# A change to a kernel

A Trainium2 kernel in Tile. Each change is traced through the code before it is run; then its result is given, and at the end why.

## The inputs

From the reference program:

~~~python
kernel_name = 'mk_macaron_d1_jaxref_r4_9d5a06'
~~~

The reference program's inputs, by name, type and shape:

~~~text
L0_attn_x: float32 [4, 1024, 256]
L0_attn_lnq_s: float32 [256]
L0_attn_lnq_b: float32 [256]
L0_attn_Wq: float32 [256, 1024]
L0_attn_bq: float32 [1024]
L0_attn_lnk_s: float32 [256]
L0_attn_lnk_b: float32 [256]
L0_attn_Wk: float32 [256, 1024]
L0_attn_bk: float32 [1024]
L0_attn_lnv_s: float32 [256]
L0_attn_lnv_b: float32 [256]
L0_attn_Wv: float32 [256, 1024]
L0_attn_bv: float32 [1024]
L0_attn_Wo: float32 [1024, 256]
L0_attn_bo: float32 [256]
L0_attn_lnm_s: float32 [256]
L0_attn_lnm_b: float32 [256]
L0_attn_W1: float32 [256, 512]
L0_attn_b1: float32 [512]
L0_attn_W2: float32 [512, 256]
L0_attn_b2: float32 [256]
L0_ffn_gate_W: float32 [256, 8]
L0_ffn_W1: float32 [8, 256, 128]
L0_ffn_b1: float32 [8, 128]
L0_ffn_W2: float32 [8, 128, 256]
L0_ffn_b2: float32 [8, 256]
L0_ffn_Ws1: float32 [256, 128]
L0_ffn_bs1: float32 [128]
L0_ffn_Ws2: float32 [128, 256]
L0_ffn_bs2: float32 [256]
L0_ffn_route_scale: float32 []
~~~

## The kernel

This version passes the check below. Parts that the changes do not touch are left out, as marked.

~~~python
import math
import concourse.bass as bass
import concourse.tile as tile
from concourse import mybir, bass_isa
from concourse.masks import make_identity
F32 = mybir.dt.float32
F16 = mybir.dt.float16
I32 = mybir.dt.int32
AF = mybir.ActivationFunctionType
ALU = mybir.AluOpType
AX = mybir.AxisListType
PSUM = bass.MemoryType.PSUM
P = 128
D = 256
S = 1024
NT = S // P
H = 16
HD = 64
NPAIR = H // 2
E = 8
HID = 128
MH = 512
EPS = 1e-5
CX = 4.0
CXA = 0.125
CQK = 2.0
AQK = CXA * CQK
CV = 256.0
AV = CXA * CV
CWO = 32.0
CW1 = 32.0
CG = 16.0
CW2 = 32.0
NOSYNC = mybir.DependencyInfo(mybir.DependencyClass.NoSync, mybir.DependencyReason.DATA)
ORDER = (8, 0, 1, 2, 3, 4, 5, 6, 7)
GP = ()
LP = ()
BC = 0
KEEP = 1
SPL = 1
OD = 4
TQ = 0
BXF = 1
BWQ = 1
QG = 'sync'
QO = 'sync'
JL = 0.3
BX = 2
AHEAD = 1
KW = 8
FILL = 0.75
JOBS = (0.35, 0.35, 0.35, 0.1)
BLD = 2
BU = 4
BGB = 2
BH = 1
BAT = 2
PR = (0, 200, 50)
XP = 1
AP_ = 1
SY = 3
OY = 0
MY = 0
GELU_C = 0.044715
PN = 1
RB = 1
BWO = 1
PLO = 8
HACT = (0, 0, 1)
NPT = 4
BPT = 3
BPK = 4
LT = 1
LV = 4
class Job:
    def __init__(self, prep, burst, second, after=None, dep=None):
        self.prep, self.burst, self.second = prep, burst, second
        self.after, self.dep, self.done = after, dep, False
class Kernel:
    def __init__(self, tc, a, nb):
        self.tc, self.nc, self.a, self.nb = tc, tc.nc, a, nb
        self.n = 0
        self.fill, self.owed = [], 0.0
        self.jobs, self.job_owed, self.runner, self.idle = [], 0.0, self.run_jobs(), True
        self.behind = None
        self.before, self.since, self.in_gelu = {}, {}, False
        self.held, self.kept = {}, []
        self.paced = []
    def tile(self, pool, shape, dt, tag, **kw):
        self.n += 1
        return pool.tile(shape, dt, tag=tag, name=f"{tag}_{self.n}", **kw)
    def S_(self):
        return self.tile(self.psS, [P, 1024], F32, "S")[:]
    def F_(self):
        return self.tile(self.psF, [P, 512], F32, "F")
    def run(self):
        tc = self.tc
        with tc.tile_pool(name="const", bufs=1) as self.cp, \
             tc.tile_pool(name="main", bufs=1) as self.mp, \
             tc.tile_pool(name="dram", bufs=1, space=bass.MemoryType.DRAM) as self.dp, \
             tc.tile_pool(name="psS", bufs=2, space=PSUM) as self.psS, \
             tc.tile_pool(name="psA", bufs=1, space=PSUM) as self.psA, \
             tc.tile_pool(name="psF", bufs=2, space=PSUM) as self.psF:
            self.x1d = [self.tile(self.dp, [S, D], F32, f"x1d{b}") for b in range(self.nb)]
            self.gd = self.tile(self.dp, [2 * self.nb, E, S], F32, "gd")
            self.av = self.tile(self.psA, [P, 4, P], F32, "av", bufs=2)
            self.xa, self.h, self.ln1, self.unbiased = {}, {}, {}, []
            with tc.tile_pool(name="setup", bufs=3) as self.sp:
# ... lines 109 to 121 left out
            with tc.tile_pool(name="att", bufs=1) as self.ap:
# ... lines 123 to 125 left out
                self.finish_jobs(self.last)
    def push(self, rank, g):
        at = len(self.fill)
        while at and self.fill[at - 1][0] > rank:
            at -= 1
        self.fill.insert(at, (rank, g))
        return g
    def pump(self, budget, job_budget):
        self.owed += budget
        while self.owed > 0 and self.fill:
            self.step()
        self.owed = min(self.owed, 1.0)
        self.job_owed += job_budget
        while self.job_owed > 0 and not (self.idle and not self.jobs):
            self.job_step()
        self.job_owed = min(self.job_owed, 1.0)
    def step(self):
        item = self.fill[0]
        c = next(item[1], None)
        if c is None:
            self.fill.remove(item)
        else:
            self.owed -= c
    def job_step(self):
        self.job_owed -= next(self.runner)
    def run_jobs(self):
        last = None
        def prep_next():
            if self.jobs and (self.jobs[0].dep is None or self.jobs[0].dep.done):
                next(self.jobs[0].prep, None)
        def end():
            nonlocal last
            if last is not None:
                for c in last.after() if last.after else ():
                    yield c
                last.done = True
                last = None
        while True:
# ... lines 164 to 172 left out
            hp = self.tile(self.mp, [P, 2, E + 1, 512], F16, "hp", bufs=BH)
# ... lines 174 to 182 left out
    def late(self, i, name):
        if name is not None:
            self.tc.add_manual_dep(i.ins, name, NOSYNC, reason="order")
    def tabled(self, out, in_, func, **kw):
        i = self.nc.scalar.activation(out, in_, func, **kw).ins
        gelu = func == AF.Gelu
        if gelu != self.in_gelu:
            self.before, self.since, self.in_gelu = self.since, {}, gelu
        for name in [self.since["last"]] if func != AF.Tanh and "last" in self.since else self.before.values():
            self.tc.add_manual_dep(i, name, NOSYNC, reason="table order")
        self.since[i.name if func == AF.Tanh else "last"] = i.name
    def drain(self, g=None):
        while self.fill and (g is None or any(x[1] is g for x in self.fill)):
            self.step()
    def finish_jobs(self, jobs):
        while not all(j.done for j in jobs):
            self.job_step()
    def finish(self, g):
        for _ in g:
            pass
    def split_w(self, src, scale, col, name, width):
        nc = self.nc
        C = src.shape[1]
        if name is None:
            hi = self.tile(self.sp, [P, C, width], F16, "sph", bufs=2)
            lo = self.tile(self.sp, [P, C, width], F16, "spl", bufs=2)
        else:
            hi = self.cp.tile([P, C, width], F16, tag=name + "h", name=name + "h")
            lo = self.cp.tile([P, C, width], F16, tag=name + "l", name=name + "l")
# ... lines 212 to 226 left out
        return hi, lo, go()
    def split_to(self, src, scale, col, dram, at):
        C, width = src.shape[1:]
        hi, lo, g = self.split_w(src, scale, col, None, width)
        yield from g
        for i, t in enumerate((hi, lo)):
            self.nc.sync.dma_start(dram[i, :, at:at + C * width].rearrange("p (c n) -> p c n", c=C), t[:])
    def split_now(self, *args):
        hi, lo, g = self.split_w(*args)
        for _ in g:
            pass
        return hi, lo
    def cols(self, ap, n, name):
        t = self.cp.tile([P, n], F32, tag=name, name=name)
        self.nc.sync.dma_start(t[:], ap.rearrange("(c p) -> p c", p=P), allow_slow_non_contiguous=True)
        return t
    def load_w(self, ap, c, width):
        t = self.tile(self.sp, [P, c, width], F32, "wload")
        self.nc.sync.dma_start(t[:], ap.rearrange("(c p) n -> p c n", p=P))
        return t
    def bias_cols(self, w, bcol, scale, base, name):
        nc = self.nc
        n = base.shape[1]
        out = self.cp.tile([P, n], F32, tag=name, name=name)
        ps = self.av[:, 0, :]
# ... lines 252 to 257 left out
        nc.vector.tensor_tensor(out[:], ps[:, :n], base[:], ALU.add)
        nc.vector.tensor_scalar(out[:], out[:], scale, None, ALU.mult)
        return out
    def row_bcast(self, ap, n, name):
        t = self.cp.tile([P, n], F32, tag=name, name=name)
        self.nc.sync.dma_start(t[:], ap.rearrange("(o n) -> o n", o=1).broadcast_to([P, n]))
        return t
    def setup_ffn(self):
        nc, a, cp = self.nc, self.a, self.cp
        self.ident = cp.tile([P, P], F32, tag="ident", name="ident")
        make_identity(nc, self.ident[:])
        gw = self.tile(self.sp, [P, 2, E], F32, "gwl", bufs=1)
        nc.sync.dma_start(gw[:], a["gW"].rearrange("(c p) n -> p c n", p=P))
        self.rs = self.row_bcast(a["rs"], 1, "rs")
        wf = self.tile(self.sp, [P, E + 1, 512], F32, "wf", bufs=1)
        for kc in range(2):
            nc.sync.dma_start(wf[:, :E, kc * HID:(kc + 1) * HID],
                              a["W1f"][:, kc * P:(kc + 1) * P, :].rearrange("e p h -> p e h"))
            nc.sync.dma_start(wf[:, E, kc * HID:(kc + 1) * HID], a["Ws1"][kc * P:(kc + 1) * P, :])
        self.b1 = cp.tile([P, E + 1], F32, tag="b1f", name="b1f")
        nc.sync.dma_start(self.b1[:, :E], a["b1f"].rearrange("e p -> p e"), allow_slow_non_contiguous=True)
        nc.sync.dma_start(self.b1[:, E:], a["bs1"].rearrange("(p o) -> p o", o=1), allow_slow_non_contiguous=True)
        nc.sync.dma_start(wf[:, :E, 2 * HID:], a["W2f"].rearrange("e p n -> p e n"))
        nc.sync.dma_start(wf[:, E, 2 * HID:], a["Ws2"])
        b2 = self.tile(self.sp, [E + 1, 1, D], F32, "b2f", bufs=1)
        nc.sync.dma_start(b2[:E, 0, :], a["b2f"])
        nc.sync.dma_start(b2[E:E + 1, 0, :], a["bs2"].rearrange("(o n) -> o n", o=1))
        self.gw = self.split_now(gw, CW1, None, "gw", E)
        self.rank = cp.tile([P, NT, E], F32, tag="rank", name="rank")
        nc.gpsimd.iota(self.rank[:], [[0, NT], [-1, E]], base=E, channel_multiplier=0,
                       allow_small_or_imprecise_dtypes=True)
        self.gth = cp.tile([E + 1, S], F16, tag="gth", name="gth")
        self.gtl = cp.tile([E + 1, S], F16, tag="gtl", name="gtl")
        nc.gpsimd.memset(self.gth[:], CG)
        nc.gpsimd.memset(self.gtl[:], 0.0)
        yield 0
        self.wfs = cp.tile([P, E + 1, 2, 512], F16, tag="wfs", name="wfs")
        for e in range(E + 1):
            self.late(nc.scalar.mul(self.wfs[:, e, 0, :], wf[:, e, :], CW1), self.held["hi"])
            nc.vector.scalar_tensor_tensor(self.wfs[:, e, 1, :], wf[:, e, :], CW1, self.wfs[:, e, 0, :],
                                           ALU.mult, ALU.subtract)
        self.b2h = cp.tile([E + 1, D], F16, tag="b2h", name="b2h")
        self.b2l = cp.tile([E + 1, D], F16, tag="b2l", name="b2l")
        nc.scalar.mul(self.b2h[:], b2[:, 0, :], CW2)
        nc.vector.scalar_tensor_tensor(self.b2l[:], b2[:, 0, :], CW2, self.b2h[:], ALU.mult, ALU.subtract)
    def setup_attention(self):
        nc, a, cp = self.nc, self.a, self.cp
        self.mk = cp.tile([1, 2, P], F16, tag="mk", name="mk")
        nc.gpsimd.memset(self.mk[:], 0.0)
        nc.gpsimd.memset(self.mk[:, 0, P - 1:P], -999.0)
        nc.gpsimd.memset(self.mk[:, 1, 0:1], 1.0)
        self.V = []
        for i in range(2):
            t = cp.tile([P, NT, 2, 129], F16, tag=f"V{i}", name=f"V{i}")
            nc.gpsimd.memset(t[:, :, :, 64:65], 1.0)
            self.V.append(t)
        yield 0
        self.wqd = self.tile(self.dp, [NPAIR, P, 3, 2, 2, P], F16, "wqd")
        self.bqkv = []
        for i, n in enumerate("qkv"):
            s = self.cols(a[f"ln{n}_s"], 2, f"ln{n}s")
            bc = self.cols(a[f"ln{n}_b"], 2, f"ln{n}b")
            base = self.cols(a[f"b{n}"], NPAIR, f"b{n}base")
            w = self.load_w(a[f"W{n}"], 2, H * HD)
            bias = self.bias_cols(w, bc, AQK if i < 2 else AV, base, f"bias{n}")
            yield 0
            hi, lo, g = self.split_w(w, CQK if i < 2 else CV, s, None, H * HD)
            yield from g
            for l, t in enumerate((hi, lo)):
                for kc in range(2):
                    nc.sync.dma_start(self.wqd[:, :, i, l, kc].rearrange("c p n -> p c n"),
                                      t[:, kc].rearrange("p (c n) -> p c n", c=NPAIR))
            self.bqkv.append(bias)
        self.wod = self.tile(self.dp, [2, P, 8 * D], F16, "wod")
        w = self.load_w(a["Wo"], 8, D)
        self.bo = self.row_bcast(a["bo"], D, "bo")
        bv = self.tile(self.sp, [P, NPAIR, P], F32, "bvb", bufs=1)
        nc.vector.tensor_copy(bv[:], self.bqkv[2][:].unsqueeze(2).to_broadcast([P, NPAIR, P]))
        ps = self.av[:, 2:4, :].rearrange("p a b -> p (a b)")
        for c in range(NPAIR):
            nc.tensor.matmul(ps, bv[:, c, :], w[:, c, :], start=(c == 0), stop=(c == NPAIR - 1))
        nc.vector.scalar_tensor_tensor(self.bo[:], ps, 1.0 / AV, self.bo[:], ALU.mult, ALU.add)
        yield from self.split_to(w, CWO, None, self.wod, 0)
        s = self.cols(a["lnm_s"], 2, "lnms")
        bc = self.cols(a["lnm_b"], 2, "lnmb")
        base = self.cols(a["b1"], 4, "b1base")
        w = self.load_w(a["W1"], 2, MH)
        self.mb1 = self.bias_cols(w, bc, 1.0, base, "mb1")
        hi, lo, g = self.split_w(w, CW1, s, "mw1", MH)
        yield from g
        self.mw1 = hi, lo
        w = self.load_w(a["W2"], 4, D)
        hi, lo, g = self.split_w(w, CW2, None, "mw2", D)
        yield from g
        self.mw2 = hi, lo
        self.mb2 = self.row_bcast(a["b2"], D, "mb2")
    def stats(self, x, mv, r, twice=False):
        nc = self.nc
        for t in range(4):
            st = self.tile(self.mp, [P, 6], F32, "bst", bufs=2)
            nc.vector.bn_stats(st[:], x[:, t, :])
            nc.vector.bn_aggr(mv[:, t, :], st[:])
            if t % 2:
                yield 0
        k = 2 if twice else 1
        v = self.tile(self.mp, [P, 4, 2], F32, "var", bufs=2)[:, :, :k]
        nc.vector.tensor_scalar(v[:, :, 0], mv[:, :, 1], EPS, None, ALU.add)
        if twice:
            nc.vector.scalar_tensor_tensor(v[:, :, 1], v[:, :, 0], EPS, mv[:, :, 1], ALU.mult, ALU.add)
        o = r[:, :, :k]
        u = self.tile(self.mp, [P, 4, 2], F32, "rsq", bufs=2)[:, :, :k]
        nc.vector.tensor_scalar(o.bitcast(I32), v.bitcast(I32), 1, None, ALU.logical_shift_right)
        nc.vector.tensor_scalar(o.bitcast(I32), o.bitcast(I32), -1, 0x5f3759df, ALU.mult, ALU.add)
        for _ in range(3):
            nc.vector.tensor_tensor(u, o, o, ALU.mult)
            nc.vector.scalar_tensor_tensor(u, u, -0.5, v, ALU.mult, ALU.mult)
            nc.vector.scalar_tensor_tensor(o, u, 1.5, o, ALU.add, ALU.mult)
        nc.vector.tensor_scalar(o[:, :, k - 1], o[:, :, k - 1], CXA if twice else CX, None, ALU.mult)
        yield 0
    def ln_tiles(self, name, bufs=2):
        return (self.tile(self.mp, [P, 4, 2], F32, name + "mv", bufs=bufs),
                self.tile(self.mp, [P, 4, 2], F32, name + "r", bufs=bufs))
    def transposed(self, x, mv, r, xt, dma):
        nc = self.nc
        for g in range(0, 4, 2):
            xn = self.tile(self.mp, [P, 2, D], F32, "ld", bufs=BLD)
            for t in range(2):
                i = g + t
                nc.vector.tensor_scalar(xn[:, t, :], x[:, i, :], mv[:, i, 0:1], r[:, i:i + 1],
                                        ALU.subtract, ALU.mult)
            if dma:
                st = self.tile(self.mp, [P, 2, 2, D], F16, "xs", bufs=2)
# ... lines 390 to 404 left out
    def half_tile(self):
        return self.tile(self.mp, [P, 4, 4, P], F16, "xF", bufs=BXF)
    def mm(self, *args, start, **kw):
        i = self.nc.tensor.matmul(*args, start=start, **kw).ins
        if start and self.behind is not None:
            self.tc.add_manual_dep(i, self.behind, NOSYNC, reason="pace")
    def mm3(self, out, wh, wl, xh, xl, first=True, last=True):
        mm = self.mm
        mm(out, wh, xh, start=first, stop=False)
        mm(out, wh, xl, start=False, stop=False)
        mm(out, wl, xh, start=False, stop=last)
    def router(self, xt, slot, half, burst):
# ... lines 417 to 419 left out
        ps = self.S_() if burst else self.F_()
# ... lines 421 to 425 left out
        def new(tag):
            return self.tile(wk, [P, n, E], F32, tag)[:]
        def new1(tag):
            return self.tile(wk, [P, n], F32, tag)[:]
# ... lines 430 to 460 left out
        for i in range(2):
            nc.vector.tensor_tensor(tops[i], tops[i], den, ALU.mult)
            nc.vector.tensor_tensor(ones[i], ones[i], tops[i].unsqueeze(2).to_broadcast([P, n, E]), ALU.mult)
        nc.vector.tensor_tensor(g, ones[0], ones[1], ALU.add)
        yield 0
        gt = self.tile(wk, [E, 512], F32, "ld", bufs=BLD)
        ps = self.S_() if burst else self.F_()
        for t in range(4):
            last = nc.tensor.transpose(ps[:E, t * P:(t + 1) * P], g[:, t, :], self.ident[:])
        self.held.setdefault("gates", last.ins.name)
        o = slice(half * 512, half * 512 + 512)
        nc.scalar.copy(gt[:], ps[:E, :512])
        getattr(nc, QO).dma_start(self.gd[slot, :, o], gt[:])
        nc.scalar.copy(self.gth[:E, o], gt[:])
        last = nc.vector.tensor_tensor(self.gtl[:E, o], gt[:], self.gth[:E, o], ALU.subtract)
        self.held.setdefault("router", last.ins.name)
        yield 0
    def ffn(self, x, slot, half, burst, after, dep=None):
        nc, wk = self.nc, self.mp
        mm = self.mm
        xt = None
        def prep():
            nonlocal xt
            mv, r = self.ln_tiles("f")
            yield from self.stats(x(), mv, r)
            xt = self.half_tile()
            yield from self.transposed(x(), mv, r[:, :, 0], xt, not burst)
            yield from self.router(xt, slot, half, burst)
        def burst(hp):
            hs = slice(half * 512, half * 512 + 512)
            for i, e in enumerate(ORDER):
                ps = self.F_()
                for kc in range(2):
                    ks = slice(kc * HID, (kc + 1) * HID)
                    self.mm3(ps[:].rearrange("p (t c) -> p t c", t=4), self.wfs[:, e, 0, ks], self.wfs[:, e, 1, ks],
                             xt[:, :, kc, :], xt[:, :, 2 + kc, :], first=(kc == 0), last=(kc == 1))
                u = self.tile(wk, [P, 512], F32, "u", bufs=BU)
                self.tabled(u[:], ps[:], AF.Gelu, bias=self.b1[:, e:e + 1], scale=1.0 / (CX * CW1))
                if e == E:
                    nc.scalar.mul(hp[:, 0, e], u[:], CG)
                    nc.vector.scalar_tensor_tensor(hp[:, 1, e], u[:], CG, hp[:, 0, e], ALU.mult, ALU.subtract)
                    continue
                gb = self.tile(wk, [P, 512], F32, "gb", bufs=BGB)
                getattr(nc, QG).dma_start(gb[:], self.gd[slot, e, hs].unsqueeze(0).broadcast_to([P, 512]))
                (nc.gpsimd if e in GP else nc.vector).tensor_tensor(u[:], u[:], gb[:], ALU.mult)
                nc.scalar.copy(hp[:, 0, e], u[:])
                (nc.gpsimd if e in LP else nc.vector).tensor_tensor(hp[:, 1, e], u[:], hp[:, 0, e], ALU.subtract)
            yield BC
        def second(t, hp):
            acc = self.F_()[:, :D]
            ts = slice(t * P, (t + 1) * P)
            tg = slice(half * 512 + t * P, half * 512 + (t + 1) * P)
            for n, e in enumerate(ORDER):
                wh, wl = self.wfs[:, e, 0, 256:], self.wfs[:, e, 1, 256:]
                self.mm3(acc, hp[:, 0, e, ts], hp[:, 1, e, ts], wh, wl, first=(n == 0), last=False)
                if (n + 1) % SY == 0 and n < E:
                    yield .325 * SY
            self.mm3(acc, self.gth[:, tg], self.gtl[:, tg], self.b2h[:], self.b2l[:], first=False)
            xs = x()[:, t, :]
            nc.vector.scalar_tensor_tensor(xs, acc, 0.5 / (CG * CW2), xs, ALU.mult, ALU.add)
            yield .325 * ((E + 1) % SY or SY)
        return Job(prep(), burst, second, after, dep)
    def half_of(self, a, half):
        return a[half * 512:half * 512 + 512].rearrange("(t p) d -> p t d", p=P)
    def load_x(self, b, half):
        x = self.tile(self.mp, [P, 4, D], F32, "x", bufs=BX)
        getattr(self.nc, QO).dma_start(x[:], self.half_of(self.a["x"][b], half))
        return x
    def front(self, b, xs=None):
# ... lines 530 to 532 left out
        def job(half):
            def x():
                if half not in xs:
                    xs[half] = self.load_x(b, half)
                return xs[half]
            def after():
                getattr(nc, QO).dma_start(self.half_of(self.x1d[b], half), x()[:])
                ln = self.ln_tiles("a", 6)
                self.ln1[b].append(ln)
                yield from self.stats(x(), *ln, True)
                if b == 0:
                    yield from self.front_ln(b, half, x())
            return self.ffn(x, 2 * b, half, b == 0, after=after)
        return [job(0), job(1)]
    def front_ln(self, b, half, x=None):
        nc, mp = self.nc, self.mp
        if half == 0:
            self.h[b] = self.tile(mp, [P, NT, D], F32, "h", bufs=2)
            self.xa[b] = self.tile(mp, [P, NT, 4, P], F16, "xA")
        hs = slice(half * 4, half * 4 + 4)
        h, xa = self.h[b][:, hs], self.xa[b][:, hs]
        if x is None:
            x = h
            getattr(nc, QO).dma_start(h, self.half_of(self.x1d[b], half))
        mv, r = self.ln1[b][half]
        yield from self.transposed(x, mv, r[:, :, 1], xa, b > 0)
        for t in range(4):
            nc.vector.tensor_scalar(h[:, t, :], x[:, t, :], mv[:, t, 0:1], r[:, t, 0:1], ALU.subtract, ALU.mult)
        self.unbiased.append(h)
        if b:
            self.add_bo()
        yield 0
    def add_bo(self):
        for h in self.unbiased:
            self.nc.gpsimd.tensor_tensor(h, h, self.bo[:].unsqueeze(1).to_broadcast([P, 4, D]), ALU.add)
        self.unbiased = []
    def project_qk(self, b, p):
        nc = self.nc
        xa = self.xa[b]
        if (b, p) not in self.wq:
            self.load_wq(b, p)
        w = self.wq[b, p]
        st = self.tile(self.ap, [P, 2, 2, S], F16, "qk", bufs=2)
        self.staged[b, p] = st
        for i in range(2):
            wh, wl, bias = w[:, i, 0], w[:, i, 1], self.bqkv[i]
            hi, lo = st[:, i, 0], st[:, i, 1]
            for g in range(2):
                o = slice(g * 512, g * 512 + 512)
                ps = self.F_()
                for kc in range(2):
                    self.mm3(ps[:].rearrange("p (t c) -> p t c", t=4), wh[:, kc], wl[:, kc],
                             xa[:, g * 4:g * 4 + 4, kc, :], xa[:, g * 4:g * 4 + 4, 2 + kc, :],
                             first=(kc == 0), last=(kc == 1))
                nc.scalar.activation(hi[:, o], ps[:], AF.Identity, bias=bias[:, p:p + 1], scale=1.0)
                nc.vector.scalar_tensor_tensor(lo[:, o], ps[:], bias[:, p:p + 1], hi[:, o], ALU.add, ALU.subtract)
                yield 1.3
    def load_wq(self, b, p):
        w = self.tile(self.mp, [P, 3, 2, 2, P], F16, "wq", bufs=BWQ)
        self.nc.sync.dma_start(w[:], self.wqd[p])
        self.wq[b, p] = w
    def stack(self, b, p, j):
        dma = self.nc.sync.dma_start
        st = self.staged[b, p]
        own, other = slice(j * 64, j * 64 + 64), slice(64 - j * 64, 128 - j * 64)
        AC = self.tile(self.ap, [P, 2, S], F16, "AC", bufs=2)
        dma(AC[own], st[own, :, 0])
        dma(AC[other], st[own].rearrange("p i l s -> p (i l) s")[:, 1:3])
        self.stacks[b, p, j] = AC[:, 0], AC[:, 1], st[own, 0, 0], st[own, 1, 1]
    def project_v(self, b, p):
        nc = self.nc
        xa = self.xa[b]
        V = self.V[(b * NPAIR + p) % 2]
        w = self.wq.pop((b, p))
        wh, wl = w[:, 2, 0], w[:, 2, 1]
        for g in range(2):
            ps = self.F_()
            for t in range(4):
                for kc in range(2):
                    self.mm3(ps[:, t * P:(t + 1) * P], xa[:, g * 4 + t, kc, :], xa[:, g * 4 + t, 2 + kc, :], wh[:, kc], wl[:, kc],
                             first=(kc == 0), last=(kc == 1))
            src = ps[:].rearrange("p (t j d) -> p t j d", t=4, j=2)
            vs = V[:, g * 4:g * 4 + 4]
            nc.scalar.copy(vs[:, :, :, 0:64], src)
            nc.vector.tensor_tensor(vs[:, :, :, 65:129], src, vs[:, :, :, 0:64], ALU.subtract)
            yield 1.4
    def att_transposed(self, b, p, att):
        nc = self.nc
        st = self.tile(self.ap, [P, 2, S], F16, "pk", bufs=BPK)
        av = att[:].rearrange("p t d -> p (t d)")
        nc.scalar.copy(st[:, 0], av)
        (nc.gpsimd if AP_ else nc.vector).tensor_tensor(st[:, 1], av, st[:, 0], ALU.subtract)
        aT = self.tile(self.ap, [P, 2, S], F16, "aT", bufs=BAT)
        nc.sync.dma_start_transpose(aT[:].rearrange("p i (t c) -> p (i t) c", c=P), st[:].rearrange("p i k -> p (i k)"))
        self.aT[b, p] = aT[:, 0], aT[:, 1]
        yield 0.3
    def scores(self, i):
        nc, ap = self.nc, self.ap
        mm = nc.tensor.matmul
        b, p, j, t = self.chunks[i]
        A, C, qh, kl = self.stacks[b, p, j]
        qs = slice(t * P, (t + 1) * P)
        ps = self.S_()
        for h in range(2):
            hs = slice(h * 512, h * 512 + 512)
            mm(ps[:, hs], A[:, qs], C[:, hs], start=True, stop=False, skip_group_check=True)
            if t == 0 and h:
                mm(ps[:, S - P:], self.mk[:, 1, :], self.mk[:, 0, :], start=False, stop=False, skip_group_check=True)
            mi = mm(ps[:, hs], qh[:, qs], kl[:, hs], start=False, stop=True, skip_group_check=True)
        self.paced.append(mi.ins.name)
        mx = self.tile(ap, [P, 1], F32, "mx", bufs=4)
        nc.vector.tensor_reduce(mx[:], ps, AX.X, ALU.max, negate=True)
        pt = self.tile(ap, [P, S], F32, "pt", bufs=BPT)
        self.tabled(pt[:], ps, AF.Exp, bias=mx[:], scale=1.0)
        self.live[i] = pt
    def turned(self, i):
        nc = self.nc
        pt = self.live[i]
        pk = self.tile(self.ap, [P, 2, S], F16, "pk", bufs=BPK)
        if HACT[i % len(HACT)]:
            nc.scalar.copy(pk[:, 0], pt[:])
        else:
            nc.vector.tensor_copy(pk[:, 0], pt[:])
        s = PLO * P
        if PLO:
            nc.gpsimd.tensor_tensor(pk[:, 1, :s], pt[:, :s], pk[:, 0, :s], ALU.subtract)
        if PLO < NT:
            nc.vector.tensor_tensor(pk[:, 1, s:], pt[:, s:], pk[:, 0, s:], ALU.subtract)
        pT = self.tile(self.ap, [P, 2 * NT, P], F16, "pT", bufs=NPT)
        nc.sync.dma_start_transpose(pT[:], pk[:].rearrange("p i k -> p (i k)"))
        self.live[i] = pT
    def values(self, i):
        nc, ap = self.nc, self.ap
        mm = nc.tensor.matmul
        b, p, j, t = self.chunks[i]
        pT = self.live.pop(i)
        V = self.V[(b * NPAIR + p) % 2]
        first = t % 3 == 0
        if first:
            self.avt = self.tile(self.psA, [P, 3, 129], F32, "av", bufs=2)
            if t == 0:
                self.raw = self.tile(ap, [P, NT, 129], F32, "raw", bufs=RB)
        o = self.avt[:, t % 3, :]
        for k in range(NT):
            mm(o, pT[:, k, :], V[:, k, j, :], start=(k == 0 and first), stop=False, skip_group_check=True)
            mm(o[:, 0:65], pT[:, NT + k, :], V[:, k, j, 0:65], start=False, stop=(k == NT - 1), skip_group_check=True)
        if t == 0 and j == 0:
            self.att[b, p] = self.tile(ap, [P, NT, P], F32, "at")
        raw = self.raw
        if t % 3 == 2 or t == NT - 1:
            nc.scalar.copy(raw[:, t - t % 3:t + 1], self.avt[:, :t % 3 + 1])
        if t == NT - 1:
            rc = self.tile(ap, [P, NT], F32, "rc", bufs=2)
            nc.vector.reciprocal(rc[:], raw[:, :, 64])
            nc.gpsimd.tensor_tensor(raw[:, :, 0:64], raw[:, :, 0:64], raw[:, :, 65:129], ALU.add)
            nc.vector.tensor_tensor(self.att[b, p][:, :, j * 64:j * 64 + 64], raw[:, :, 0:64],
                                    rc[:].unsqueeze(2).to_broadcast([P, NT, 64]), ALU.mult)
    def attention(self):
        self.staged, self.stacks, self.aT, self.live, self.att, self.wq = {}, {}, {}, {}, {}, {}
        self.chunks = [(b, p, j, t) for b in range(self.nb) for p in range(NPAIR) for j in range(2)
                       for t in range(NT)]
        N = len(self.chunks)
        self.finish(self.project_qk(0, 0))
        self.finish(self.project_v(0, 0))
        self.stack(0, 0, 0)
        fronts, backs = dict(enumerate(self.fronts)), {}
        self.owed = self.job_owed = 0.0
        for k in range(2 if AHEAD else 1, min(3, self.nb)):
            self.jobs += fronts[k]
        later = []
        for i in range(N + LV):
            if i < N:
                b, p, j, t = self.chunks[i]
                nxt = (b, p + 1) if p + 1 < NPAIR else (b + 1, 0)
                more = nxt[0] < self.nb
                if j == 0 and t == 0:
                    if p + 1 == NPAIR and more:
                        self.finish_jobs(fronts[b + 1])
                        if b - 1 in backs:
                            self.finish_jobs(backs[b - 1])
                        self.push(1, self.front_ln(b + 1, 0))
                        self.push(1, self.front_ln(b + 1, 1))
                if j == 0 and t == 1:
                    self.stack(b, p, 1)
                if j == 0 and t == TQ and more:
                    qk = self.push(1, self.project_qk(*nxt))
                if j == 1 and t == 0 and more and BWQ > 1:
                    after = (nxt[0], nxt[1] + 1) if nxt[1] + 1 < NPAIR else (nxt[0] + 1, 0)
                    if after[0] < self.nb:
                        self.load_wq(*after)
                if j == 0 and t == 6 and more:
                    pv = self.push(3, self.project_v(*nxt))
                if j == 1 and t == 2 and more:
                    self.drain(qk)
                    self.stack(*nxt, 0)
                if j == 1 and t == NT - 1 and more:
                    self.drain(pv)
            if 0 <= i - LT < N:
                with self.tc.high_priority(offset=PR[0]):
                    self.turned(i - LT)
            if i < N:
                with self.tc.high_priority(offset=PR[1]):
                    self.scores(i)
            self.behind = self.paced[max(0, min(i, N - 1) - KW)]
            self.pump(FILL, JOBS[b % len(JOBS)] if more else JL)
            if 0 <= i - LV < N:
                b, p, j, t = self.chunks[i - LV]
                with self.tc.high_priority(offset=PR[2]):
                    self.values(i - LV)
                if t == NT - 1 and j == 1:
                    self.push(2, self.att_transposed(b, p, self.att.pop((b, p))))
                    if p % 2:
                        later.append((i + OD, b, p))
            if later and (i >= later[0][0] or i == N + LV - 1):
                _, b, p = later.pop(0)
                self.push(2, self.outproj(b, p - 1))
                if p == NPAIR - 1:
                    backs[b] = self.back(b)
                    self.push(2, self.queue(backs[b], b))
                    if b + 3 < self.nb:
                        fronts[b + 3] = self.front(b + 3)
                        self.push(2, self.queue(fronts[b + 3]))
    def outproj(self, b, p):
        nc, mp = self.nc, self.mp
        h = self.h[b]
        w = self.tile(mp, [P, 2, 2, D], F16, "wo", bufs=BWO)
# ... lines 759 to 772 left out
    def queue(self, jobs, b=None):
        if b == self.nb - 2:
            self.kept = jobs[-KEEP:]
            jobs = jobs[:-KEEP]
        elif b == self.nb - 1 and self.kept:
            jobs = jobs[:2] + self.kept + jobs[2:]
        self.jobs += jobs
        yield 0
    def back(self, b):
        nc, mp = self.nc, self.mp
        h = self.h[b]
        burst = b == self.nb - 1
        def half_h(half):
            return lambda: h[:, half * 4:half * 4 + 4]
        def after(half):
            getattr(nc, QO).dma_start(self.half_of(self.a["out"][b], half), half_h(half)())
            yield 0
        m = [self.mlp(b, half, half_h(half)(), burst) for half in range(2)]
        self.last = [self.ffn(half_h(half), 2 * b + 1, half, burst, lambda half=half: after(half), m[half])
                     for half in range(2)]
        return m + self.last
    def mlp(self, b, half, h, burst):
        nc, mp = self.nc, self.mp
# ... lines 796 to 798 left out
        def prep():
# ... lines 800 to 804 left out
            for g in range(0, 4, 2):
                y = self.tile(mp, [P, 2, D], F32, "ld", bufs=BLD)
# ... lines 807 to 811 left out
        def burst(hp):
            for c in range(4):
# ... lines 814 to 818 left out
                u = self.tile(mp, [P, 512], F32, "u", bufs=BU)
                v = self.tile(mp, [P, 512], F32, "u", bufs=BU)
# ... lines 821 to 828 left out
        def second(t, hp):
            acc = self.F_()[:, :D]
            ts = slice(t * P, (t + 1) * P)
            for c in range(4):
                self.mm3(acc, hp[:, 0, c, ts], hp[:, 1, c, ts], w2h[:, c, :], w2l[:, c, :],
                         first=(c == 0), last=(c == 3))
            hv = h[:, t, :]
            nc.vector.scalar_tensor_tensor(hv, acc, 1.0 / (CG * CW2), hv, ALU.mult, ALU.add)
            yield 1.3
        return Job(prep(), burst, second)
_MAP = {"x": "L0_attn_x", "gW": "L0_ffn_gate_W", "W1f": "L0_ffn_W1", "b1f": "L0_ffn_b1", "W2f": "L0_ffn_W2",
# ... lines 840 to 844 left out
def kernel(**inputs):
# ... lines 846 to 850 left out
    for short, name in _MAP.items():
# ... lines 852 to 855 left out
        aps[short] = nc.dram_tensor(f"in_{name}_dram", v.shape, mybir.dt.from_np(v.dtype), kind="ExternalInput").ap()
    shape = arrays["in_L0_attn_x_dram"].shape
    aps["out"] = nc.dram_tensor("out_0_dram", shape, F32, kind="ExternalOutput").ap()
# ... lines 859 to 863 left out
~~~

## The check

Each version is built for the chip and then run in the instruction-level simulator with its race detector on. The run must end, and the outputs must be finite and agree with the reference within bounds. A version can fail by a data race, a semaphore race, a deadlock, NaN or inf, wrong values, a read of memory that it has not written, or a refusal by the build. The simulator fills memory that was never written with NaN and refuses most reads of bytes that still belong to an earlier tile. Tile gives a tile its slot at its first write; tiles of one tag take their slots in the order in which the code first writes them, while other ready work may be reordered; a deadlock over slots is found when the kernel is built.

## Change 1, to the kernel above

~~~diff
--- before.py
+++ after.py
@@ -65,13 +65,14 @@
 PN = 1
 RB = 1
 BWO = 1
-PLO = 8
 HACT = (0, 0, 1)
-NPT = 4
 BPT = 3
 BPK = 4
 LT = 1
-LV = 4
+LV = 3
+NV = 3
+LM = 6
+CM = 256.0
 class Job:
     def __init__(self, prep, burst, second, after=None, dep=None):
         self.prep, self.burst, self.second = prep, burst, second
@@ -302,12 +303,21 @@
         nc.vector.scalar_tensor_tensor(self.b2l[:], b2[:, 0, :], CW2, self.b2h[:], ALU.mult, ALU.subtract)
     def setup_attention(self):
         nc, a, cp = self.nc, self.a, self.cp
-        self.mk = cp.tile([1, 2, P], F16, tag="mk", name="mk")
+        self.mk = cp.tile([P, 2, P], F16, tag="mk", name="mk")
         nc.gpsimd.memset(self.mk[:], 0.0)
-        nc.gpsimd.memset(self.mk[:, 0, P - 1:P], -999.0)
-        nc.gpsimd.memset(self.mk[:, 1, 0:1], 1.0)
+        nc.gpsimd.memset(self.mk[0:1, 0, P - 1:P], -999.0)
+        nc.gpsimd.memset(self.mk[0:1, 1, 0:1], 1.0)
+        self.low = []
+        for j in range(2):
+            t = cp.tile([P, 2, S], F16, tag=f"low{j}", name=f"low{j}")
+            r = 64 - 64 * j
+            nc.gpsimd.memset(t[r:r + 64], 0.0)
+            nc.gpsimd.memset(t[r:r + 1, 1, :], CM)
+            nc.sync.dma_start(t[r + 1:r + 2, 1, S - P:], self.mk[0:1, 0, :])
+            nc.sync.dma_start(t[r + 1:r + 2, 0, 0:P], self.mk[0:1, 1, :])
+            self.low.append(t)
         self.V = []
-        for i in range(2):
+        for i in range(NV):
             t = cp.tile([P, NT, 2, 129], F16, tag=f"V{i}", name=f"V{i}")
             nc.gpsimd.memset(t[:, :, :, 64:65], 1.0)
             self.V.append(t)
@@ -596,13 +606,16 @@
         st = self.staged[b, p]
         own, other = slice(j * 64, j * 64 + 64), slice(64 - j * 64, 128 - j * 64)
         AC = self.tile(self.ap, [P, 2, S], F16, "AC", bufs=2)
+        low = self.low[j]
+        parts = st[own].rearrange("p i l s -> p (i l) s")
         dma(AC[own], st[own, :, 0])
-        dma(AC[other], st[own].rearrange("p i l s -> p (i l) s")[:, 1:3])
-        self.stacks[b, p, j] = AC[:, 0], AC[:, 1], st[own, 0, 0], st[own, 1, 1]
+        dma(AC[other], parts[:, 1:3])
+        dma(low[own], parts[:, 0:4:3])
+        self.stacks[b, p, j] = AC, low
     def project_v(self, b, p):
         nc = self.nc
         xa = self.xa[b]
-        V = self.V[(b * NPAIR + p) % 2]
+        V = self.V[(b * NPAIR + p) % NV]
         w = self.wq.pop((b, p))
         wh, wl = w[:, 2, 0], w[:, 2, 1]
         for g in range(2):
@@ -626,24 +639,44 @@
         nc.sync.dma_start_transpose(aT[:].rearrange("p i (t c) -> p (i t) c", c=P), st[:].rearrange("p i k -> p (i k)"))
         self.aT[b, p] = aT[:, 0], aT[:, 1]
         yield 0.3
-    def scores(self, i):
+    def maxima(self, i):
         nc, ap = self.nc, self.ap
         mm = nc.tensor.matmul
-        b, p, j, t = self.chunks[i]
-        A, C, qh, kl = self.stacks[b, p, j]
+        b, p, j = self.heads[i // NT]
+        t = i % NT
+        AC, low = self.stacks[b, p, j]
         qs = slice(t * P, (t + 1) * P)
         ps = self.S_()
         for h in range(2):
             hs = slice(h * 512, h * 512 + 512)
-            mm(ps[:, hs], A[:, qs], C[:, hs], start=True, stop=False, skip_group_check=True)
-            if t == 0 and h:
-                mm(ps[:, S - P:], self.mk[:, 1, :], self.mk[:, 0, :], start=False, stop=False, skip_group_check=True)
-            mi = mm(ps[:, hs], qh[:, qs], kl[:, hs], start=False, stop=True, skip_group_check=True)
+            mm(ps[:, hs], AC[:, 0, qs], AC[:, 1, hs], start=True, stop=(h == 0 or t > 0), skip_group_check=True)
+        if t == 0:
+            mm(ps[:, S - P:], self.mk[:, 1, :], self.mk[:, 0, :], start=False, stop=True, skip_group_check=True)
+        if t % 4 == 0:
+            self.mx = self.tile(ap, [P, 4], F32, "mx", bufs=2)
+        nc.vector.tensor_reduce(self.mx[:, t % 4:t % 4 + 1], ps, AX.X, ALU.max, negate=True)
+        if t % 4 == 3:
+            tp = self.F_()
+            nc.tensor.transpose(tp[:4, :P], self.mx[:], self.ident[:])
+            row = self.tile(ap, [4, P], F16, "mrow", bufs=2)
+            nc.vector.tensor_scalar(row[:], tp[:4, :P], 1.0 / CM, None, ALU.mult)
+            r = 64 - 64 * j
+            to = low[r:r + 1, 0, (t - 3) * P:(t + 1) * P]
+            nc.sync.dma_start(to.rearrange("o (t c) -> o t c", c=P), row[:])
+    def scores(self, i):
+        nc, ap = self.nc, self.ap
+        mm = nc.tensor.matmul
+        AC, low = self.stacks[self.heads[i // 8]]
+        qs = slice(i % 8 // 4 * 512, i % 8 // 4 * 512 + 512)
+        ps = self.S_()
+        for c in range(2):
+            k = i % 4 * 2 + c
+            ks, o = slice(k * P, (k + 1) * P), ps[:, c * 512:c * 512 + 512]
+            mm(o, low[:, 1, ks], low[:, 0, qs], start=True, stop=False, skip_group_check=True)
+            mi = mm(o, AC[:, 1, ks], AC[:, 0, qs], start=False, stop=True, skip_group_check=True)
         self.paced.append(mi.ins.name)
-        mx = self.tile(ap, [P, 1], F32, "mx", bufs=4)
-        nc.vector.tensor_reduce(mx[:], ps, AX.X, ALU.max, negate=True)
         pt = self.tile(ap, [P, S], F32, "pt", bufs=BPT)
-        self.tabled(pt[:], ps, AF.Exp, bias=mx[:], scale=1.0)
+        self.tabled(pt[:], ps, AF.Exp)
         self.live[i] = pt
     def turned(self, i):
         nc = self.nc
@@ -653,35 +686,34 @@
             nc.scalar.copy(pk[:, 0], pt[:])
         else:
             nc.vector.tensor_copy(pk[:, 0], pt[:])
-        s = PLO * P
-        if PLO:
-            nc.gpsimd.tensor_tensor(pk[:, 1, :s], pt[:, :s], pk[:, 0, :s], ALU.subtract)
-        if PLO < NT:
-            nc.vector.tensor_tensor(pk[:, 1, s:], pt[:, s:], pk[:, 0, s:], ALU.subtract)
-        pT = self.tile(self.ap, [P, 2 * NT, P], F16, "pT", bufs=NPT)
-        nc.sync.dma_start_transpose(pT[:], pk[:].rearrange("p i k -> p (i k)"))
-        self.live[i] = pT
+        nc.gpsimd.tensor_tensor(pk[:, 1], pt[:], pk[:, 0], ALU.subtract)
+        self.live[i] = pk
     def values(self, i):
         nc, ap = self.nc, self.ap
         mm = nc.tensor.matmul
-        b, p, j, t = self.chunks[i]
-        pT = self.live.pop(i)
-        V = self.V[(b * NPAIR + p) % 2]
-        first = t % 3 == 0
-        if first:
-            self.avt = self.tile(self.psA, [P, 3, 129], F32, "av", bufs=2)
-            if t == 0:
+        b, p, j = self.heads[i // 8]
+        half, n = i % 8 // 4, i % 4
+        pk = self.live.pop(i)
+        V = self.V[(b * NPAIR + p) % NV]
+        if n == 0:
+            self.avt = [self.tile(self.psA, [P, 2, 129], F32, "av", bufs=2) for _ in range(2)]
+            if half == 0:
                 self.raw = self.tile(ap, [P, NT, 129], F32, "raw", bufs=RB)
-        o = self.avt[:, t % 3, :]
-        for k in range(NT):
-            mm(o, pT[:, k, :], V[:, k, j, :], start=(k == 0 and first), stop=False, skip_group_check=True)
-            mm(o[:, 0:65], pT[:, NT + k, :], V[:, k, j, 0:65], start=False, stop=(k == NT - 1), skip_group_check=True)
-        if t == 0 and j == 0:
-            self.att[b, p] = self.tile(ap, [P, NT, P], F32, "at")
+        for t in range(4):
+            o = self.avt[t // 2][:, t % 2, :]
+            for c in range(2):
+                ps = slice(c * 512 + t * P, c * 512 + (t + 1) * P)
+                v = V[:, n * 2 + c, j, :]
+                mm(o, pk[:, 0, ps], v, start=(n == 0 and c == 0 and t % 2 == 0), stop=False, skip_group_check=True)
+                mm(o[:, 0:65], pk[:, 1, ps], v[:, 0:65], start=False, stop=(n == 3 and c == 1),
+                   skip_group_check=True)
         raw = self.raw
-        if t % 3 == 2 or t == NT - 1:
-            nc.scalar.copy(raw[:, t - t % 3:t + 1], self.avt[:, :t % 3 + 1])
-        if t == NT - 1:
+        if n == 3:
+            for c in range(2):
+                nc.scalar.copy(raw[:, half * 4 + c * 2:half * 4 + c * 2 + 2], self.avt[c][:])
+        if i % 8 == 7:
+            if j == 0:
+                self.att[b, p] = self.tile(ap, [P, NT, P], F32, "at")
             rc = self.tile(ap, [P, NT], F32, "rc", bufs=2)
             nc.vector.reciprocal(rc[:], raw[:, :, 64])
             nc.gpsimd.tensor_tensor(raw[:, :, 0:64], raw[:, :, 0:64], raw[:, :, 65:129], ALU.add)
@@ -689,44 +721,47 @@
                                     rc[:].unsqueeze(2).to_broadcast([P, NT, 64]), ALU.mult)
     def attention(self):
         self.staged, self.stacks, self.aT, self.live, self.att, self.wq = {}, {}, {}, {}, {}, {}
-        self.chunks = [(b, p, j, t) for b in range(self.nb) for p in range(NPAIR) for j in range(2)
-                       for t in range(NT)]
-        N = len(self.chunks)
-        self.finish(self.project_qk(0, 0))
-        self.finish(self.project_v(0, 0))
-        self.stack(0, 0, 0)
+        pairs = [(b, p) for b in range(self.nb) for p in range(NPAIR)]
+        self.heads = [(b, p, j) for b, p in pairs for j in range(2)]
+        N = len(self.heads) * 8
         fronts, backs = dict(enumerate(self.fronts)), {}
         self.owed = self.job_owed = 0.0
+        later = []
+        qk, pv = {}, {}
+        def ahead(i):
+            q, s = divmod(i, 16)
+            if q < len(pairs):
+                b, p = pairs[q]
+                if s == 0:
+                    if p == 0 and b > 0:
+                        self.finish_jobs(fronts[b])
+                        if b - 2 in backs:
+                            self.finish_jobs(backs[b - 2])
+                        self.push(1, self.front_ln(b, 0))
+                        self.push(1, self.front_ln(b, 1))
+                    qk[q] = self.push(1, self.project_qk(b, p))
+                    pv[q] = self.push(1, self.project_v(b, p))
+                if s == 15:
+                    self.drain(pv[q])
+            q, s = divmod(i - 16, 16)
+            if 0 <= q < len(pairs):
+                if s in (0, 8):
+                    self.stack(*pairs[q], s // 8)
+            m = i - 17
+            if 0 <= m < N:
+                with self.tc.high_priority(offset=PR[1]):
+                    self.maxima(m)
+        A = 17 + LM
+        for i in range(A):
+            if i == 1:
+                self.drain(pv[0])
+            ahead(i)
         for k in range(2 if AHEAD else 1, min(3, self.nb)):
             self.jobs += fronts[k]
-        later = []
         for i in range(N + LV):
             if i < N:
-                b, p, j, t = self.chunks[i]
-                nxt = (b, p + 1) if p + 1 < NPAIR else (b + 1, 0)
-                more = nxt[0] < self.nb
-                if j == 0 and t == 0:
-                    if p + 1 == NPAIR and more:
-                        self.finish_jobs(fronts[b + 1])
-                        if b - 1 in backs:
-                            self.finish_jobs(backs[b - 1])
-                        self.push(1, self.front_ln(b + 1, 0))
-                        self.push(1, self.front_ln(b + 1, 1))
-                if j == 0 and t == 1:
-                    self.stack(b, p, 1)
-                if j == 0 and t == TQ and more:
-                    qk = self.push(1, self.project_qk(*nxt))
-                if j == 1 and t == 0 and more and BWQ > 1:
-                    after = (nxt[0], nxt[1] + 1) if nxt[1] + 1 < NPAIR else (nxt[0] + 1, 0)
-                    if after[0] < self.nb:
-                        self.load_wq(*after)
-                if j == 0 and t == 6 and more:
-                    pv = self.push(3, self.project_v(*nxt))
-                if j == 1 and t == 2 and more:
-                    self.drain(qk)
-                    self.stack(*nxt, 0)
-                if j == 1 and t == NT - 1 and more:
-                    self.drain(pv)
+                b = self.heads[i // 8][0]
+            ahead(i + A)
             if 0 <= i - LT < N:
                 with self.tc.high_priority(offset=PR[0]):
                     self.turned(i - LT)
@@ -734,12 +769,12 @@
                 with self.tc.high_priority(offset=PR[1]):
                     self.scores(i)
             self.behind = self.paced[max(0, min(i, N - 1) - KW)]
-            self.pump(FILL, JOBS[b % len(JOBS)] if more else JL)
+            self.pump(FILL, JOBS[b % len(JOBS)] if i < N - 16 else JL)
             if 0 <= i - LV < N:
-                b, p, j, t = self.chunks[i - LV]
+                b, p, j = self.heads[(i - LV) // 8]
                 with self.tc.high_priority(offset=PR[2]):
                     self.values(i - LV)
-                if t == NT - 1 and j == 1:
+                if (i - LV) % 8 == 7 and j == 1:
                     self.push(2, self.att_transposed(b, p, self.att.pop((b, p))))
                     if p % 2:
                         later.append((i + OD, b, p))
~~~

### Trace

1. Hunks in order.
 - Constants: `PLO` and `NPT` go; `LV = 3`, `NV = 3`, `LM = 6` and `CM = 256.0` arrive.
 - `setup_attention`: `mk` grows to 128 rows, there are two `low{j}` tiles of [P,2,S] F16, and V becomes three tiles.
 - `stack`: a third DMA goes into `low[own]`, and `stacks` now holds `AC, low`.
 - `project_v`: V index modulo 3.
 - `maxima` (new): psS, psF, tags `mx` and `mrow`, and a DMA into one row of `low`.
 - `scores`: transposed, keys on partitions.
 - `turned`: the DMA transpose and `pT` are removed.
 - `values`: two `av` tiles, `pk` as the stationary operand, and `at` taken at `i % 8 == 7`.
 - `attention`: `ahead` runs 23 steps in front.

2. Do the operands still give q·k? For j=0, `AC[own]` receives q-hi and k-hi. `parts[:, 1:3]` puts q-lo and k-hi in the other half. So `AC[:,0]` is [qhi; qlo] and `AC[:,1]` is [khi; khi]. `parts[:, 0:4:3]` takes planes 0 and 3, q-hi and k-lo, into `low`. The two matmuls of `scores` sum the same three products as before, transposed.

3. Who writes the other 64 rows of `low`? With r=64 for j=0 and r=0 for j=1, `memset(t[r:r + 64], 0.0)` fills both planes. Row r of plane 1 becomes 256. Row r+1 gets the mask vectors by DMA: -999 at key 1023 and 1 at query 0. The engine writes start at partitions 64 or 0, and only DMA starts at r+1. The mask product thus lands on the same element as before. No row stays unwritten.

4. Does rounding the maximum to F16 spoil values? Row r of plane 0 holds -max/256 rounded, and it multiplies 256 for every key of a query. A rounding error is one common factor per query, which `reciprocal(rc[:], raw[:, :, 64])` divides out. Leaving qhi·klo out of the maximum only shifts the same factor. The exponent stays near or below zero, so F16 `pk` does not overflow at ordinary score sizes.

5. `maxima` by hand. At t=0 both halves start, the second with stop false, then the mask matmul stops the last 128 columns; `mk` rows 1..127 are zero. The four reductions fill all of `mx` before `transpose(tp[:4, :P], ...)`. VectorE reads PSUM and writes `row` in SBUF as F16, so the 4-byte PSUM write rule is not touched. The DMA has destination [1,4,128] and source [4,128]: 512 elements each, in the same order. The ranks differ; no printed line shows a builder check on rank, and the Trainium skill does not say. This remains a residual risk only.

6. Is the maximum in place before use? Main trip i calls `ahead(i + 23)`, hence `maxima(i+6)`, then `scores(i)`. Scores 0..3 need maxima 0..3, done in the prologue at ahead 17..20. Scores 4 needs maxima 7, issued at main trip 1. A middle head starts at 8h and needs 8h+3, while 8h+6 is already issued. For its second half at 8h+4, 8h+7 is needed and 8h+10 is issued. Tile orders the DMA by the tile access.

7. Is `low` or `AC` overwritten too early? Head h is stacked at ahead(8h+16), main trip 8h-7. Head h-2, with the same j and the same AC slot, ends with scores 8h-9. Its last read precedes. The new row r is first written at maxima 8h+3, main trip 8h-3, also later. For the last head the same arithmetic holds. Closed.

8. V reuse. Pair q is projected between main trips 16q-23 and 16q-8, and `values` reads it until 16q+18. Pair q+3 starts at 16q+25. Pair q+2 would start at 16q+9, which is why three are needed. The ones column is set in all three by `for i in range(NV)`.

9. PSUM accumulation. The two `av` tiles of 1032 bytes each have their own bank. In each, only t%2==0, c=0, n=0 starts and clears the bank's bits. The t%2==1 tile then overwrites clear bits in columns 129..257, and its lo product adds onto columns just written. No second start falls within the accumulation. Banks: psS 4, av 2, psF 2, total 8.

10. Slots. `pk` has 4: `turned(k)` is issued at trip k+1, and `values(k-3)` at trip k. One `att_transposed` tile fits between without a circular wait. `pt` is read one trip later. `raw` is first written at n==3, after the previous head's readers. In psF, `tp` finishes inside one call; an `acc` of `second` can be held across yields, which leaves the other slot. `outproj` is partly left out.

11. Can `at`, with one slot, lock? `att_transposed` is pushed at trip 16q+18 and the next `at` is first written at 16q+26. Rank 1 now holds 5.2+2.8 units per pair, pushed at trip residue 9 and spent at 0.75 by about residue 4. A pending `outproj` precedes the reader. From residue 7 through the next residue 8 there are 18 pumps, 13.5 units, plus up to 1.0 carried. The need before the reader is 8 plus the `outproj` cost, so it is met unless that hidden cost exceeds about 6. The margin is thin and undecidable from the printed lines. No lock is shown.

12. Prologue and batch edge. `drain(pv[0])` at i=1 runs qk first, because an equal rank keeps push order. At s=0 of a new batch, `finish_jobs(fronts[b])` precedes both `front_ln` calls. The previous `project_v` was drained at s=15, so `xA` and `wq` with one slot each are free of later readers. `backs[b-2]` was queued about a batch earlier. Closed.

13. Space: `pT` frees 16384 bytes, while `low` adds 8192, V 4128 and `mrow` 512. Use shrinks. The DMA transpose in `att_transposed` stays, with Tile supplying its waits.

14. Weighing: values, masks, lifetimes and banks close. The riskiest new access is the one-row DMA into `low`, closed for order by maxima running six trips ahead of `self.scores(i)`. The open risks are that DMA's unequal ranks (build) and the thin `at` margin (deadlock); neither is shown to fail. The forecast is a pass.

Verdict before the run: it passes the check (chance of passing: 70 in 100).

### Result

The version deadlocked.

~~~text
DeadlockException: Deadlock detected!
Tile wo_858_5413 (needed by I-5414, InstDMACopy from kernel.py::794) is waiting for a slot of tag 'wo' of pool 'main' (bufs=1); all of that tag's slots are held by wo_692_4387.
Tile at_447_2886 (needed by I-2890, InstTensorTensor from kernel.py::720) is waiting for a slot of tag 'at' of pool 'att' (bufs=1); all of that tag's slots are held by at_331_2118.
Tile wq_597_3773 (needed by I-3774, InstDMACopy from kernel.py::602) is waiting for a slot of tag 'wq' of pool 'main' (bufs=1); all of that tag's slots are held by wq_522_3256.
Tile raw_455_2920 (needed by I-3208, InstTensorCopy from kernel.py::713) is waiting for a slot of tag 'raw' of pool 'att' (bufs=1); all of that tag's slots are held by raw_398_2514.
Tile x_799_5027 (needed by I-5028, InstDMACopy from kernel.py::537) is waiting for a slot of tag 'x' of pool 'main' (bufs=2); all of that tag's slots are held by x_215_1256, x_509_3184.
Tile av_516_3224 (needed by I-3226, InstMatmult from kernel.py::707) is waiting for a slot of tag 'av' of pool 'psA' (bufs=2); all of that tag's slots are held by av_453_2918, av_454_2919.
Tile pk_529_3297 (needed by I-3298, InstTensorCopy from kernel.py::686) is waiting for a slot of tag 'pk' of pool 'att' (bufs=4); all of that tag's slots are held by pk_463_2976, pk_468_3007, pk_513_3214, pk_519_3246.
Tile pt_544_3397 (needed by I-3398, InstActivation from kernel.py::188) is waiting for a slot of tag 'pt' of pool 'att' (bufs=3); all of that tag's slots are held by pt_521_3254, pt_531_3305, pt_539_3361.
Tile S_555_3485 (needed by I-3486, InstMatmult from kernel.py::652) is waiting for a slot of tag 'S' of pool 'psS' (bufs=2); all of that tag's slots are held by S_543_3392, S_551_3434.
If the tiles on a line above must be live at the same time, raise bufs= for their tag or give some of them another tag.
  line 894, in kernel: with tile.TileContext(nc, schedule_with_timeline_sim=True) as tc:
~~~

## Trying a fix

Step 11 names the fault but leaves it unshown: `at_447` (I-2890) waits for `at_331`, whose readers in `att_transposed` are issued later. Its budget misses that `drain(pv[0])` now follows `self.owed = self.job_owed = 0.0` and leaves 8 units of debt. A repair must issue the reader first.

~~~diff
--- before.py
+++ after.py
@@ -757,4 +757,5 @@
                 self.drain(pv[0])
             ahead(i)
+        self.owed = 0.0
         for k in range(2 if AHEAD else 1, min(3, self.nb)):
             self.jobs += fronts[k]
@@ -773,8 +774,10 @@
             if 0 <= i - LV < N:
                 b, p, j = self.heads[(i - LV) // 8]
+                if i - LV > 7 and (i - LV) % 16 == 7:
+                    self.drain(at)
                 with self.tc.high_priority(offset=PR[2]):
                     self.values(i - LV)
                 if (i - LV) % 8 == 7 and j == 1:
-                    self.push(2, self.att_transposed(b, p, self.att.pop((b, p))))
+                    at = self.push(2, self.att_transposed(b, p, self.att.pop((b, p))))
                     if p % 2:
                         later.append((i + OD, b, p))
~~~

The drain issues the old `at` reader before the next `at` is written, whatever `outproj` costs; the reset keeps prologue work out of the budget. The drain also pulls forward queued projections. V, `qk`, `wq` and the two `aT` slots stand free of later readers there, and `pk` holds three live tiles plus this one. New risks are bunched work in psF, left-out lines, and value errors or races that the deadlock hid. Chance of passing: 77 in 100.

The patched version passed the check.

The run confirms that the whole patched version builds and matches the reference; it was not run on a chip. It cures the fault, since the order of emission changed and the single `at` slot stayed. Neither the reset nor the drain was run alone. The try's "A repair must issue the reader first" is too strong: a reader emitted later can still be scheduled, if nothing that it needs waits on the stalled work. The forecast's `aT` claim rests partly on left-out lines of `outproj`. A late drain gives up paced projections by emitting them in a bunch.

## Why change 1 failed

A one-slot tile's last reader may be emitted after the write that waits for the slot only if the reader can still run, because ready work may be reordered. Here it cannot: tiles of one tag are first written in program order, and the late transpose takes a `pk` tile behind those that wait for `values`. Before the change, `finish` ran the first projections without charging `owed`, and `project_v` stood at rank 3, behind the rank-2 transpose.

On a chip. The build stops while the instructions are being ordered, so no program exists and nothing reaches a chip.

The trace in hindsight. Step 11 went wrong. "pushed at trip residue 9 and spent at 0.75 by about residue 4" assumed a zero balance. The clamp `min(self.owed, 1.0)` bounds credit and leaves debt alone. The debt of 8 is cut to 2 by trips 0 to 7, and the drain at trip 8 makes it 10, so the 21 pumps of trips 0 to 20 buy no step. The drain at trip 24 leaves about -6, and trip 25 pushes another pair at rank 1, so the transpose pushed at trip 18 misses trip 26. The step's 18 pumps "From residue 7 through the next residue 8" are also too many: the pair is pushed at residue 9, so 16 pumps, 12 units, follow the push through the next residue 8. The step's escape, an unknown `outproj` cost, is beside the point here: `later` releases the first `outproj` at trip 38.

Step 12 quoted the prologue drain for order and missed its charge. Step 10's "fits between without a circular wait" holds only if the transpose is emitted in time; emitted late, its `pk` tile closes the cycle. Step 14 named the `at` margin yet ranked it as not shown. The patched version keeps the single `at` slot. The row DMA of step 5 with unequal ranks was not what the build refused, and it stands unchanged in the patched version, which passed.

To carry over. When a change moves work into a budgeted queue, run the balance from the first trip, including what forced drains charge. Then check that the reader of a one-slot tile is emitted before that tag's next first write or, where it comes later, that neither its inputs nor its own tiles wait behind the stalled work.
